# A change to a kernel

A Trainium2 kernel in Tile. Each change is traced through the code before it is run; then its result is given, and at the end why.

## The inputs

From the reference program:

~~~python
kernel_name = 'mk_macaron_d1_jaxref_r4_f21ebb'
_drawn_inputs = setup_inputs
def setup_inputs(seed: int=0):
    np.random.seed(seed)
    _w = jnp.asarray
    def _L0_attn_setup():
        import math
        import jax, jax.numpy as jnp
        import numpy as np
        K_TOP = 8
        D_HEAD = 32
        def causal_topk_adjacency(x, K):
            B, T, D = x.shape
            sim = jnp.einsum('btd,bsd->bts', x, x) / math.sqrt(D)
            causal = jnp.tril(jnp.ones((T, T), dtype=bool), k=-1)
            neg = jnp.finfo(sim.dtype).min
            sim_m = jnp.where(causal[None], sim, neg)
            vals, idx = jax.lax.top_k(sim_m, K)
            valid = (vals > neg).astype(x.dtype)
            b = jnp.arange(B)[:, None, None]
            t = jnp.arange(T)[None, :, None]
            A = jnp.zeros((B, T, T), x.dtype).at[b, t, idx].max(valid)
            return A
        key = jax.random.key(seed)
        ks = jax.random.split(key, 3)
        B, T, D = (2, 1024, 256)
        x = jax.random.normal(ks[0], (B, T, D), dtype=jnp.float32)
        W_q = jax.random.normal(ks[1], (D_HEAD, D), dtype=jnp.float32) * (1.0 / math.sqrt(D))
        W_k = jax.random.normal(ks[2], (D_HEAD, D), dtype=jnp.float32) * (1.0 / math.sqrt(D))
        gain = jnp.ones((D,), dtype=jnp.float32)
        bias = jnp.zeros((D,), dtype=jnp.float32)
        log_mix = jnp.zeros((), dtype=jnp.float32)
        log_scale = jnp.zeros((), dtype=jnp.float32)
        return {'x': x, 'W_q': W_q, 'W_k': W_k, 'gain': gain, 'bias': bias, 'log_mix': log_mix, 'log_scale': log_scale}
    _L0_attn_in = _L0_attn_setup()
    def _L0_ffn_setup():
        import jax, jax.numpy as jnp
        import numpy as np
        DIM = 256
        N_EXPERTS = 8
        D_FF = 512
        TOP_K = 2
        key = jax.random.key(seed)
        ks = jax.random.split(key, 5)
        s = 0.02
        return {'x': jax.random.normal(ks[0], (2, 512, DIM), dtype=jnp.float32), 'gate_w': jax.random.normal(ks[1], (N_EXPERTS, DIM), dtype=jnp.float32) * s, 'w1': jax.random.normal(ks[2], (N_EXPERTS, D_FF, DIM), dtype=jnp.float32) * s, 'w2': jax.random.normal(ks[3], (N_EXPERTS, DIM, D_FF), dtype=jnp.float32) * s, 'w3': jax.random.normal(ks[4], (N_EXPERTS, D_FF, DIM), dtype=jnp.float32) * s}
    _L0_ffn_in = _L0_ffn_setup()
    _d = {'L0_attn_x': _L0_attn_in['x'], 'L0_attn_W_q': _L0_attn_in['W_q'], 'L0_attn_W_k': _L0_attn_in['W_k'], 'L0_attn_gain': _L0_attn_in['gain'], 'L0_attn_bias': _L0_attn_in['bias'], 'L0_attn_log_mix': _L0_attn_in['log_mix'], 'L0_attn_log_scale': _L0_attn_in['log_scale'], 'L0_ffn_gate_w': _L0_ffn_in['gate_w'], 'L0_ffn_w1': _L0_ffn_in['w1'], 'L0_ffn_w2': _L0_ffn_in['w2'], 'L0_ffn_w3': _L0_ffn_in['w3']}
    _x0 = _d['L0_attn_x']
    _d['L0_attn_x'] = jax.random.normal(jax.random.fold_in(jax.random.key(seed), 1), (8, 512, 256), dtype=_x0.dtype)
    del _x0
    return _d
def setup_inputs(seed=0):
    import zlib
    import numpy as np
    out = dict(_drawn_inputs(seed))
    spreads = {'L0_attn_gain': (1.0, 0.2), 'L0_attn_bias': (0.0, 0.1)}
    factors = {'L0_ffn_gate_w': 3.228, 'L0_ffn_w1': 2.873, 'L0_ffn_w2': 2.877, 'L0_ffn_w3': 2.881}
    for name, (base, spread) in spreads.items():
        noise = np.random.default_rng([zlib.crc32(name.encode()), seed]).standard_normal(out[name].shape)
        drawn = base * np.exp(spread * noise) if base else spread * noise
        out[name] = jnp.asarray(drawn.astype(out[name].dtype))
    for name, factor in factors.items():
        out[name] = (out[name] * factor).astype(out[name].dtype)
    return out
~~~

## The kernel

This version passes the check below. Parts that the changes do not touch are left out, as marked.

~~~python
import math
from contextlib import ExitStack, nullcontext
import concourse.bass as bass
import concourse.tile as tile
from concourse import mybir
from concourse.masks import make_identity
from concourse._compat import with_exitstack
F32 = mybir.dt.float32
I32 = mybir.dt.int32
U32 = mybir.dt.uint32
AF = mybir.ActivationFunctionType
ALU = mybir.AluOpType
AX = mybir.AxisListType
PSUM = bass.MemoryType.PSUM
DRAM = bass.MemoryType.DRAM
P = 128
SLOTS = 256
PAD = SLOTS
EPS = 1e-5
NEG = -3.4028234663852886e38
HIT = 3.0e38
MASKED = -1.0e9
# ... lines 23 to 37 left out
):
    nc = tc.nc
    B, T, D = x.shape
    DH = wqT.shape[1]
    E = gwT.shape[1]
    KD = D // P
    FF = wexp.shape[1] // (3 * KD)
    KF = FF // P
    NC = T // P
    NJ = B * NC
    N = B * T
    NH = SLOTS // P
    def most_tiles(m):
        return (2 * m + E * (SLOTS - 1)) // SLOTS
    def least_full(m):
        return max((2 * m - E * (SLOTS - 1) + SLOTS - 1) // SLOTS, 0)
    NT = most_tiles(N)
    NG = NT * NH
    const = ctx.enter_context(tc.tile_pool(name="const", bufs=1))
    dram = ctx.enter_context(tc.tile_pool(name="dram", bufs=1, space=DRAM))
    wpool = ctx.enter_context(tc.tile_pool(name="wpool", bufs=3))
    work = ctx.enter_context(tc.tile_pool(name="work", bufs=2))
    small = ctx.enter_context(tc.tile_pool(name="small", bufs=4))
    route_pool = ctx.enter_context(tc.tile_pool(name="route", bufs=1))
    ps_h = ctx.enter_context(tc.tile_pool(name="ps_h", bufs=3, space=PSUM))
    ps_x = ctx.enter_context(tc.tile_pool(name="ps_x", bufs=1, space=PSUM))
    ps_y = ctx.enter_context(tc.tile_pool(name="ps_y", bufs=1, space=PSUM))
    ps_a = ctx.enter_context(tc.tile_pool(name="ps_a", bufs=3, space=PSUM))
    ident = const.tile([P, P], F32, tag="ident", name="ident")
    make_identity(nc, ident)
    ones = const.tile([P, P], F32, tag="ones", name="ones")
    nc.vector.memset(ones, 1.0)
    zeros = const.tile([P, D], F32, tag="zeros", name="zeros")
    nc.vector.memset(zeros, 0.0)
    before = const.tile([P, P], F32, tag="before", name="before")
# ... lines 73 to 75 left out
    def iota(name, shape, pattern, base=0, channel_multiplier=0):
        t = const.tile(shape, F32, tag=name, name=name)
        nc.gpsimd.iota(
            t, pattern=pattern, base=base, channel_multiplier=channel_multiplier, allow_small_or_imprecise_dtypes=True
        )
        return t
# ... lines 82 to 90 left out
    HALF = B // 2 * NC
    keep = const.tile([P, E, HALF], F32, tag="keep", name="keep")
    nc.vector.memset(keep, 1.0)
    nc.vector.memset(keep[:, :, 0:1], 0.0)
    gw_sb = const.tile([P, KD, E], F32, tag="gw_sb", name="gw_sb")
    nc.scalar.dma_start(gw_sb, gwT.rearrange("(k p) e -> p k e", p=P))
    gmean = const.tile([P, E], F32, tag="gmean", name="gmean")
    pgm = ps_a.tile([P, E], F32, tag="pa", name="pgm")
# ... lines 99 to 101 left out
    gwc = const.tile([P, KD, E], F32, tag="gwc", name="gwc")
    nc.vector.tensor_sub(gwc, gw_sb, gmean.unsqueeze(1).to_broadcast([P, KD, E]))
    wkq_sb = const.tile([P, KD, P // DH, DH], F32, tag="wkq_sb", name="wkq_sb")
    gain_sb = const.tile([P, D], F32, tag="gain_sb", name="gain_sb")
    bias_sb = const.tile([P, D], F32, tag="bias_sb", name="bias_sb")
    mix_in = const.tile([P, 1], F32, tag="mix_in", name="mix_in")
    scale_in = const.tile([P, 1], F32, tag="scale_in", name="scale_in")
    mix = const.tile([P, 1], F32, tag="mix", name="mix")
    rest = const.tile([P, 1], F32, tag="rest", name="rest")
    mix_gain = const.tile([P, D], F32, tag="mix_gain", name="mix_gain")
    scale = const.tile([P, 1], F32, tag="scale", name="scale")
    def load_parameters():
        for n in range(P // DH):
            nc.sync.dma_start(wkq_sb[:, :, n, :], (wqT if n % 2 else wkT).rearrange("(k p) h -> p k h", p=P))
        nc.sync.dma_start(gain_sb, gain.to_broadcast([P, D]))
        nc.sync.dma_start(bias_sb, bias.to_broadcast([P, D]))
        nc.sync.dma_start(mix_in, log_mix.to_broadcast([P, 1]))
        nc.sync.dma_start(scale_in, log_scale.to_broadcast([P, 1]))
    def derive_parameters():
        nc.scalar.activation(mix, mix_in, AF.Sigmoid)
        nc.vector.tensor_scalar(rest, mix, -1.0, 1.0, ALU.mult, ALU.add)
        nc.vector.tensor_scalar(mix_gain, gain_sb, mix, None, ALU.mult)
        sp_abs = const.tile([P, 1], F32, tag="sp_abs", name="sp_abs")
        nc.vector.scalar_tensor_tensor(sp_abs, scale_in, -1.0, scale_in, ALU.mult, ALU.min)
        sp_exp = const.tile([P, 1], F32, tag="sp_exp", name="sp_exp")
        nc.scalar.activation(sp_exp, sp_abs, AF.Exp)
        sp_log = const.tile([P, 1], F32, tag="sp_log", name="sp_log")
        nc.scalar.activation(sp_log, sp_exp, AF.Ln, bias=1.0)
        nc.vector.scalar_tensor_tensor(scale, scale_in, 0.0, sp_log, ALU.max, ALU.add)
        nc.vector.tensor_scalar(scale, scale, 0.01, None, ALU.add)
    first = []
    for i in range(2):
        t = const.tile([P, 2 * P], F32, tag=f"first{i}", name=f"first{i}")
        nc.vector.memset(t[:, P:], -MASKED)
        first.append(t)
    later = const.tile([P, P], F32, tag="later", name="later")
# ... lines 138 to 141 left out
    for i in range(2):
        t = const.tile([P, T], F32, tag=f"queries{i}", name=f"queries{i}")
        nc.vector.memset(t, 0.0)
        queries.append(t)
    def moments(mv, src, chunks, name):
        stats = small.tile([P, NC, 6], F32, tag="stats", name=f"stats_{name}_{chunks[0]}")
        for c in chunks:
            nc.vector.bn_stats(stats[:, c, :], src[:, c, :])
            nc.vector.bn_aggr(mv[:, c, :], stats[:, c, :])
    def inverse_root(y, var, name):
        n = var.shape[-1]
        v = small.tile([P, n], F32, tag="ln_v", name=f"v_{name}")
        nc.vector.tensor_scalar(v, var, EPS, None, ALU.add)
        half = small.tile([P, n], I32, tag="ln_half", name=f"half_{name}")
        nc.vector.tensor_scalar(half, v.bitcast(I32), 1, None, ALU.logical_shift_right)
        guess = small.tile([P, n], I32, tag="ln_guess", name=f"guess_{name}")
        nc.vector.tensor_scalar(guess, half, -1.0, float(0x5F3759DF), ALU.mult, ALU.add)
        last = guess.bitcast(F32)
        for i in range(3):
            if i == 1:
                yield
            a = small.tile([P, n], F32, tag="ln_a", name=f"a{i}_{name}")
            nc.vector.scalar_tensor_tensor(a, last, -0.5, v, ALU.mult, ALU.mult)
            nc.vector.tensor_mul(a, a, last)
            z = y if i == 2 else small.tile([P, n], F32, tag=f"ln_y{i}", name=f"y{i}_{name}")
            nc.vector.scalar_tensor_tensor(z, a, 1.5, last, ALU.add, ALU.mult)
            last = z
    def normalised(src, mv, y, name):
        xn = work.tile([P, NC, D], F32, tag="xn", name=f"xn_{name}", bufs=3)
        for c in range(NC):
            nc.vector.tensor_scalar(
                xn[:, c, :], src[:, c, :], mv[:, c, 0:1], y[:, c : c + 1], ALU.subtract, ALU.mult
            )
        return xn
    def transposed(xn, name):
        xnT = work.tile([P, KD, T], F32, tag="xnT", name=f"xnT_{name}")
        for k in range(KD):
            pt = ps_a.tile([P, 512], F32, tag="pa", name=f"pt_{name}_{k}")
            for c in range(NC):
                nc.tensor.transpose(pt[:, c * P : (c + 1) * P], xn[:, c, k * P : (k + 1) * P], ident)
            nc.scalar.copy(xnT[:, k, :], pt[:, :T])
        return xnT
    class Ffn:
        def __init__(self, name, i):
            self.name, self.row_of = name, row_of[i]
            self.base = PAD + i * N
            def state(tag, shape):
                return const.tile(shape, F32, tag=f"{tag}_{name}", name=f"{tag}_{name}")
# ... lines 190 to 198 left out
            self.tiles = state("tiles", [P, 1])
            for t in (self.count, self.offset, self.table, self.owner, self.done):
                nc.gpsimd.memset(t, 0.0)
        def gates(self, b, columns):
            pg = ps_a.tile([P, NC, E], F32, tag="pa", name=f"pg_{self.name}_{b}")
            for c in range(NC):
                for k in range(KD):
                    nc.tensor.matmul(
                        pg[:, c, :],
                        lhsT=columns[:, k, c * P : (c + 1) * P],
                        rhs=gwc[:, k, :],
                        start=(k == 0),
                        stop=(k == KD - 1),
                    )
            nc.scalar.copy(self.logits[:, :, b * NC : (b + 1) * NC], pg.rearrange("p c e -> p e c"))
    rows_d = dram.tile([PAD + 2 * N, D], F32, tag="rows_d", name="rows_d")
    def clear_rows():
        for t in (rows_d, out):
            nc.sync.dma_start(
                t[:PAD, :].rearrange("(h p) d -> p h d", p=P), zeros.unsqueeze(1).to_broadcast([P, PAD // P, D])
            )
    def seq_rows(t, ffn, b):
        return t[ffn.base + b * T : ffn.base + (b + 1) * T, :].rearrange("(c p) d -> p c d", p=P)
    def ffn_begin(b, src, ffn):
        name = f"{ffn.name}_{b}"
        nc.sync.dma_start(seq_rows(out, ffn, b), src)
        mv = small.tile([P, NC, 2], F32, tag="mv", name=f"mv_{name}")
        columns = transposed(src, name)
        moments(mv, src, range(NC // 2), name)
        yield
        ffn.gates(b, columns)
        moments(mv, src, range(NC // 2, NC), name)
        y = ffn.rstd[:, b * NC : (b + 1) * NC]
        yield
        yield from inverse_root(y, mv[:, :, 1], name)
        yield
        xn = normalised(src, mv, y, name)
        nc.sync.dma_start(seq_rows(rows_d, ffn, b), xn)
        yield
    sizes = {}
    def route(ffn, s0, S, select, times=False):
        name = f"{ffn.name}_{s0}"
        J = S * NC
        ids = most_tiles((s0 + S) * T)
        ng = ids * NH
        js = slice(s0 * NC, s0 * NC + J)
        def rt(shape, tag, dt=F32):
            n = math.prod(shape[1:])
            room = route_pool.tile([P, sizes.setdefault(tag, n)], dt, tag=tag, name=f"{tag}_{name}")
            axes = "abc"[: len(shape) - 1]
            kinds = dict(zip(axes, shape[1:]))
            return room[:, :n].rearrange(f"p ({' '.join(axes)}) -> p {' '.join(axes)}", **kinds)
        def jb(t):
            return t.unsqueeze(1).to_broadcast([P, E, J])
        def eb(t):
            return t.unsqueeze(2).to_broadcast([P, E, J])
        def over_experts(dst, src, op):
            nc.vector.tensor_reduce(dst, src.rearrange("p e j -> p j e"), AX.X, op)
        def flat(t):
            return t.rearrange("p e j -> p (e j)")
        logits = ffn.logits[:, :, js]
        picks, tops = [], []
        left = logits
        for i in range(2):
# ... lines 263 to 272 left out
            if i == 0:
                left = rt([P, E, J], "left")
                nc.vector.scalar_tensor_tensor(left, pick, NEG, logits, ALU.mult, ALU.add)
            picks.append(pick)
            tops.append(top)
# ... lines 278 to 281 left out
        yield
        if not times:
            yield
        pc = ps_a.tile([P, 2, E * J], F32, tag="pa", name=f"pc_{name}")
        for i, lhsT in enumerate((before, ones)):
            nc.tensor.matmul(pc[:, i, :], lhsT=lhsT, rhs=flat(both), start=True, stop=True)
        starts = rt([P, E, J], "starts")
        nc.vector.tensor_copy(starts, keep[:, :, :J])
# ... lines 290 to 293 left out
        upto = rt([P, E, J], "upto")
        nc.vector.tensor_tensor_scan(flat(upto), flat(starts), flat(chunk), 0.0, ALU.mult, ALU.add)
        yield
        place = rt([P, E, J], "place")
        nc.vector.tensor_sub(flat(place), flat(upto), pc[:, 1, :])
        nc.vector.tensor_add(flat(place), flat(place), pc[:, 0, :])
        yield
        rows = rt([P, S + 1, E], "rows")
# ... lines 302 to 309 left out
        tiles = rt([P, S + 1, E], "tiles")
# ... lines 311 to 314 left out
        nc.vector.tensor_sub(opens[:, 1:, :], tiles[:, 1:, :], tiles[:, :S, :])
        opened = rt([P, S + 1, E], "opened")
        nc.vector.tensor_tensor_scan(
            flat(opened), ones[:, : (S + 1) * E], flat(opens), 0.0, ALU.mult, ALU.add
# ... lines 319 to 322 left out
        def by_expert(t):
            return t.rearrange("p s e -> p e s")
# ... lines 325 to 355 left out
        wts = rt([P, 2, J], "wts")
        den = rt([P, J], "den")
        nc.vector.tensor_scalar(den, e2, 1.0, None, ALU.add)
        nc.vector.reciprocal(den, den)
        nc.vector.tensor_scalar(wts[:, 0, :], den, 0.5, None, ALU.mult)
        nc.vector.tensor_mul(wts[:, 1, :], e2, wts[:, 0, :])
        yield
        def spread(t):
            return t.unsqueeze(3).to_broadcast([P, E, S, NC])
        by_seq = place.rearrange("p e (s c) -> p e s c", c=NC)
        dest = rt([P, E, S, NC], "dest")
        nc.vector.tensor_tensor(dest, by_seq, spread(until), ALU.is_ge)
        nc.vector.tensor_mul(dest, dest, spread(diff))
        nc.vector.tensor_add(dest, dest, spread(offs[:, :, :S]))
        nc.vector.scalar_tensor_tensor(dest, dest, float(SLOTS), by_seq, ALU.mult, ALU.add)
        yield
        slot = rt([P, 2, J], "slot", I32)
# ... lines 373 to 386 left out
        nc.vector.tensor_sub(value, ffn.row_of[:, :, js], cell)
        if select.kind != "rest":
            yield
            left_i = rt([P, E], "left_i", I32)
            nc.vector.tensor_scalar(left_i, rows_i[:, S, :], SLOTS - 1, None, ALU.bitwise_and)
            some = rt([P, E], "some")
            nc.vector.tensor_scalar(some, left_i, float(P if select.kind == "last" else SLOTS - 1), None, ALU.is_lt)
            partial = rt([P, E], "partial")
            nc.vector.tensor_add(partial, offs[:, :, S], tiles[:, S, :])
            nc.vector.tensor_mul(partial, partial, some)
            nc.vector.tensor_scalar(partial, partial, -1.0, part_of, ALU.add, ALU.is_equal)
            nc.vector.tensor_reduce(ffn.part, partial, AX.X, ALU.add)
            nc.vector.tensor_tensor(ffn.full, part_of, opened[:, S, E - 1 : E], ALU.is_lt)
            nc.vector.tensor_sub(ffn.full, ffn.full, ffn.part)
        yield
        pl = ps_a.tile([P, 2, ng], F32, tag="pa", name=f"pl_{name}")
        R = 4
        def chunks(t, r):
            return t.rearrange("p i j -> p (i j)")[:, r : r + R].unsqueeze(2)
        def multiply(r, in_lane, put):
            for q in range(R):
                nc.tensor.matmul(
                    pl, lhsT=in_lane[:, q, :], rhs=put[:, q, :, :ng], start=(r + q == 0), stop=(r + q == 2 * J - 1)
                )
        choice = select.choose()
        built = []
        for r in range(0, 2 * J, R):
            if len(built) > 1:
                multiply(*built.pop(0))
            in_lane = small.tile([P, R, P], F32, tag="in_lane", name=f"in_lane_{name}_{r}", bufs=3)
            nc.vector.tensor_tensor(
                in_lane, lane_of.unsqueeze(1).to_broadcast([P, R, P]), chunks(lane, r).to_broadcast([P, R, P]),
                ALU.is_equal,
            )
            in_group = small.tile([P, R, NG], F32, tag="in_group", name=f"in_group_{name}_{r}", bufs=2)
            nc.vector.tensor_tensor(
                in_group[:, :, :ng], group_of[:, :ng].unsqueeze(1).to_broadcast([P, R, ng]),
                chunks(group, r).to_broadcast([P, R, ng]), ALU.is_equal,
            )
            if not times:
                yield
                if built:
                    multiply(*built.pop(0))
            put = small.tile([P, R, 2, NG], F32, tag="put", name=f"put_{name}_{r}", bufs=3)
            (nc.gpsimd if times else nc.vector).tensor_mul(
                put[:, :, 0, :ng], in_group[:, :, :ng], chunks(value, r).to_broadcast([P, R, ng])
            )
            if times:
                for q in range(R):
                    w = wts.rearrange("p i j -> p (i j)")[:, r + q : r + q + 1]
                    nc.scalar.activation(put[:, q, 1, :ng], in_group[:, q, :ng], AF.Copy, scale=w)
            else:
                nc.vector.tensor_mul(put[:, :, 1, :ng], in_group[:, :, :ng], chunks(wts, r).to_broadcast([P, R, ng]))
            built.append((r, in_lane, put))
            next(choice, None)
            yield
        if not times:
            yield
        while built:
            multiply(*built.pop(0))
            if built:
                yield
        yield from choice
        yield
        known = ffn.table[:, :, :ids, :]
        nc.vector.tensor_add(known, known, pl.rearrange("p n (t h) -> p n t h", h=NH))
        yield
        yield from select.give(ids)
    class Select:
        def __init__(self, ffn, s0, p0, p1, kind, others=None):
            self.ffn, self.p0, self.take, self.kind = ffn, p0, p1 - p0, kind
            self.others, self.shared = others, NT - p0 if others else 0
            self.name = f"{ffn.name}_s{s0}"
            self.tokens = self.wslot = self.wrow = self.ends = None
        def rt(self, shape, tag):
            return route_pool.tile(shape, F32, tag=f"sel_{tag}", name=f"{tag}_{self.name}")
        def choose(self):
            ffn, take, name = self.ffn, self.take, self.name
            free = self.rt([P, 2], "free")
            nc.vector.tensor_scalar(free[:, 0:1], ffn.done, -1.0, 1.0, ALU.mult, ALU.add)
            if self.kind != "rest":
                nc.vector.tensor_mul(free[:, 0:1], free[:, 0:1], ffn.full)
            nc.vector.tensor_copy(free[:, 1:2], ffn.part if self.kind == "last" else ffn.done)
            yield
            pk = ps_a.tile([P, 2, 2], F32, tag="pa", name=f"pk_{name}")
            for i, lhsT in enumerate((before, ones)):
                nc.tensor.matmul(pk[:, i, :], lhsT=lhsT, rhs=free, start=True, stop=True)
            yield
            rank = self.rt([P, 2, 2], "rank")
            nc.vector.tensor_copy(rank, pk)
            spot = self.rt([P, 2], "spot")
            if self.kind == "last":
                nc.vector.tensor_add(spot[:, 0:1], rank[:, 0, 1:2], rank[:, 1, 0:1])
                nc.vector.tensor_sub(spot[:, 0:1], spot[:, 0:1], rank[:, 0, 0:1])
                nc.vector.scalar_tensor_tensor(
                    spot[:, 0:1], spot[:, 0:1], free[:, 1:2], rank[:, 0, 0:1], ALU.mult, ALU.add
                )
                nc.vector.tensor_add(free[:, 0:1], free[:, 0:1], free[:, 1:2])
                self.ends = const.tile([P, 2], I32, tag=f"ends_{name}", name=f"ends_{name}")
# ... lines 486 to 488 left out
                )
            elif self.others:
                nc.vector.tensor_scalar(spot[:, 1:2], self.others.ffn.tiles, -float(self.p0), 0.0, ALU.add, ALU.max)
                nc.vector.tensor_add(spot[:, 0:1], rank[:, 0, 0:1], spot[:, 1:2])
            else:
                nc.vector.tensor_copy(spot[:, 0:1], rank[:, 0, 0:1])
            self.visit = self.rt([P, NT], "visit")
            nc.vector.tensor_scalar(
                self.visit[:, :take], tile_of[:, :take], spot[:, 0:1], free[:, 0:1], ALU.is_equal, ALU.mult
            )
            if self.kind == "full":
# ... lines 500 to 502 left out
            self.owners = self.rt([P, P], "owners")
            nc.vector.tensor_scalar(self.owners, ones, ffn.owner, float(P), ALU.mult, ALU.mult)
            yield
            pw = ps_a.tile([P, NT], F32, tag="pa", name=f"pw_{name}")
            nc.tensor.matmul(pw[:, :take], lhsT=self.owners, rhs=self.visit[:, :take], start=True, stop=True)
            yield
            wrow = const.tile([P, take], I32, tag=f"wrow_{name}", name=f"wrow_{name}")
            n = self.shared
            if n:
                nc.vector.tensor_add(wrow[:, :n], pw[:, :n], self.others.wrow[:, self.others.take - n :])
            nc.vector.tensor_scalar(wrow[:, n:], pw[:, n:take], part_of, None, ALU.add)
            self.wrow = wrow
        def give(self, ids):
            ffn, take, name = self.ffn, self.take, self.name
            pT = ps_a.tile([P, 2, NH, P], F32, tag="pa", name=f"pT_{name}")
# ... lines 518 to 524 left out
            po = ps_a.tile([P, 2, NH, take], F32, tag="pa", name=f"po_{name}")
# ... lines 526 to 531 left out
            tokens = const.tile([P, NH, take], I32, tag=f"tokens_{name}", name=f"tokens_{name}")
            wslot = const.tile([P, NH, take], F32, tag=f"wslot_{name}", name=f"wslot_{name}")
# ... lines 534 to 544 left out
    def gather(dst, table, index):
        nc.gpsimd.indirect_dma_start(
            out=dst,
            out_offset=None,
            in_=table,
            in_offset=bass.IndirectOffsetOnAxis(ap=index.bitcast(U32), axis=0),
        )
    class ExpertTile:
        def __init__(self, i, tokens, select, columns):
            self.name, self.i, self.routed, self.columns = f"{select.name}_{i}", i, select, columns
            self.rows_d, self.acc_d = (t[: select.ffn.base + tokens, :] for t in (rows_d, out))
            self.w = None
            self.place = lambda pool, shape, tag, name, **kw: pool.tile(shape, F32, tag=tag, name=name, **kw)
        def fetch_weights(self):
            i, w = self.i, self.place(wpool, [P, 3 * KD * FF], tag="w", name=f"w_{self.name}")
            row = nc.sync.value_load(self.routed.wrow[0:1, i : i + 1], min_val=0, max_val=(E - 1) * P)
            nc.sync.dma_start(w, wexp[bass.ds(row, P), :])
            self.w1 = w[:, : KD * FF].rearrange("p (k f) -> p k f", k=KD)
            self.w3 = w[:, KD * FF : 2 * KD * FF].rearrange("p (k f) -> p k f", k=KD)
            self.w2 = w[:, 2 * KD * FF :].rearrange("p (k d) -> p k d", k=KF)
            self.w = w
        def fetch_rows(self):
            self.rows = []
            for h, c in enumerate(self.columns):
                xr = self.place(wpool, [P, D], tag=f"xr{h}", name=f"xr{h}_{self.name}")
                gather(xr, self.rows_d, self.routed.tokens[:, c : c + 1])
                self.rows.append(xr)
        def turn(self):
            pt = self.place(ps_x, [P, KD, SLOTS], tag="px", name=f"ptx_{self.name}")
            for k in range(KD):
                for h, xr in enumerate(self.rows):
                    nc.tensor.transpose(pt[:, k, h * P : (h + 1) * P], xr[:, k * P : (k + 1) * P], ident)
            self.xT = self.place(work, [P, KD, SLOTS], tag="xT", name=f"xT_{self.name}")
            nc.vector.tensor_copy(self.xT, pt)
        def up(self, f, half=None):
            slots = slice(0, SLOTS) if half is None else slice(half * P, (half + 1) * P)
            if f == 0 and not half:
# ... lines 582 to 595 left out
        def down(self, h):
            if h == 0:
                self.py = self.place(ps_y, [P, NH, D], tag="py", name=f"py_{self.name}")
            for f in range(KF):
                nc.tensor.matmul(
                    self.py[:, h, :],
                    lhsT=self.g[:, f, h * P : (h + 1) * P],
                    rhs=self.w2[:, f, :],
                    start=(f == 0),
                    stop=(f == KF - 1),
                )
        def put(self, h):
            c = slice(self.columns[h], self.columns[h] + 1)
            y = self.place(work, [P, D], tag=f"y{h}", name=f"y{h}_{self.name}", bufs=3)
# ... lines 610 to 619 left out
    def attention(b, x1):
        mv = small.tile([P, NC, 2], F32, tag="mv", name=f"mv_at_{b}")
# ... lines 622 to 624 left out
        y = small.tile([P, NC], F32, tag="ln_y", name=f"y_at_{b}")
# ... lines 626 to 628 left out
        xn = normalised(x1, mv, y, f"at_{b}")
        own = work.tile([P, NC, D], F32, tag="own", name=f"own_{b}")
# ... lines 631 to 636 left out
        pq = ps_a.tile([P, 512], F32, tag="pa", name=f"pq_{b}")
# ... lines 638 to 642 left out
        kq = work.tile([P, T], F32, tag="kq", name=f"kq_{b}")
# ... lines 644 to 648 left out
        after = work.tile([P, D], F32, tag="after", name=f"after_{b}")
# ... lines 650 to 654 left out
        def similar(c):
            W = (c + 1) * P
            rows = slice(c * P, W)
            psim = ps_a.tile([P, 512], F32, tag="pa", name=f"psim_{b}_{c}")
# ... lines 659 to 662 left out
            sim = work.tile([P, T], F32, tag="sim", name=f"sim_{b}_{c}")
# ... lines 664 to 669 left out
        def choose(c):
            W, sim = (c + 1) * P, sims[c]
            top = small.tile([P, 8], F32, tag="top", name=f"top_{b}_{c}")
            nc.vector.max(top, sim[:, :W])
            hit = work.tile([P, T], F32, tag="hit", name=f"hit_{b}_{c}")
            nc.vector.match_replace(hit[:, :W], top, sim[:, :W], HIT)
            nc.vector.tensor_scalar(hit[:, :W], hit[:, :W], HIT, MASKED, ALU.is_lt, ALU.mult)
            if c == 0:
                nc.vector.tensor_tensor(hit[:, :P], hit[:, :P], later, ALU.min)
            hits[c] = hit
        def score(c):
            W, hit = (c + 1) * P, hits[c]
            psc = ps_a.tile([P, 512], F32, tag="pa", name=f"psc_{b}_{c}")
            nc.tensor.matmul(psc[:, :W], lhsT=q[:, c * P : W], rhs=kq[:, :W], start=True, stop=True)
            sc = first[b % 2] if c == 0 else work.tile([P, W], F32, tag=f"sc{c}", name=f"sc_{b}_{c}")
            nmax = small.tile([P, 1], F32, tag=f"nmax{c}", name=f"nmax_{b}_{c}")
            nc.vector.tensor_tensor_reduce(
                sc[:, :W], hit[:, :W], psc[:, :W], -1.0, HIT, ALU.add, ALU.min, nmax
            )
            scores[c] = sc, nmax
        def exponential(c):
            W = max(c + 1, 2) * P
            sc, nmax = scores[c]
            ex = work.tile([P, T], F32, tag="ex", name=f"ex_{b}_{c}")
            tot = small.tile([P, 1], F32, tag=f"tot{c}", name=f"tot_{b}_{c}")
            nc.scalar.activation(ex[:, :W], sc[:, :W], AF.Exp, bias=nmax, scale=-1.0, accum_out=tot)
            exs[c] = ex, tot
        def turn(c):
            W = max(c + 1, 2) * P
            if c == 0:
                ex, tot = exs[c]
                nc.vector.scalar_tensor_tensor(tot, ex[:, P : P + 1], float(T - 2 * P), tot, ALU.mult, ALU.add)
            pt = ps_a.tile([P, 512], F32, tag="pa", name=f"pte_{b}_{c}")
            for s in range(W // P):
                nc.tensor.transpose(pt[:, s * P : (s + 1) * P], exs[c][0][:, s * P : (s + 1) * P], ident)
            exT = work.tile([P, T], F32, tag="exT", name=f"exT_{b}_{c}")
            nc.vector.tensor_scalar(exT[:, :W], pt[:, :W], 0.0, None, ALU.max)
            exTs[c] = exT
        def message(c):
            W = max(c + 1, 2) * P
            pm = ps_a.tile([P, 512], F32, tag="pa", name=f"pm_{b}_{c}")
            for s in range(W // P):
                nc.tensor.matmul(
                    pm[:, :D],
                    lhsT=exTs[c][:, s * P : (s + 1) * P],
                    rhs=after if c == 0 and s == 1 else xn[:, s, :],
                    start=(s == 0),
                    stop=(s == W // P - 1),
                )
            part = small.tile([P, 1], F32, tag="part", name=f"part_{b}_{c}")
            nc.vector.reciprocal(part, exs[c][1])
            nc.vector.tensor_scalar(part, part, 0.0, rest, ALU.max, ALU.mult)
            msg = work.tile([P, D], F32, tag="msg", name=f"msg_{b}_{c}")
            nc.vector.scalar_tensor_tensor(msg, pm[:, :D], part, gain_sb, ALU.mult, ALU.mult)
            nc.vector.tensor_add(own[:, c, :], own[:, c, :], msg)
        steps = (similar, choose, score, exponential, turn, None, message)
        for j in range(NC + len(steps) - 1):
            for lag in (1, 3, 6, 4, 2, 0):
                if 0 <= j - lag < NC:
                    steps[lag](j - lag)
            yield
        finishing.append((b, finish(b, x1, own)))
    def finish(b, x1, own):
        while place != KF - 1:
            yield
        nc.scalar.activation(own, own, AF.Gelu)
        yield
        yield
        while age < 6:
            yield
        for c in range(0, NC, 2):
            part = slice(c, c + 2)
            nc.vector.scalar_tensor_tensor(x1[:, part, :], own[:, part, :], scale, x1[:, part, :], ALU.mult, ALU.add)
            yield
        yield
        yield from ffn_begin(b, x1, second)
    first_ffn, second = Ffn("f1", 0), Ffn("f2", 1)
    AHEAD = 3
    HALF_B = B // 2
    FIRST = 6
    assert FIRST <= least_full(HALF_B * T)
    begin = Select(first_ffn, 0, 0, FIRST, "full")
    others = Select(first_ffn, HALF_B, FIRST, NT, "rest")
    def first_complete(n):
        return max(most_tiles(n * T), FIRST + E)
    EARLY = NT - HALF_B - 1
    routes, later_tiles = {}, []
    s0, p0 = 0, EARLY
    for s1, p1 in ((3, EARLY + 6), (5, EARLY + 14), (7, EARLY + 20), (B, 2 * NT)):
        assert s1 == B or p1 - NT <= least_full(s1 * T)
        select = Select(second, s0, p0, p1, "last" if s1 == B else "full", None if s0 else others)
        routes[s1] = (second, s0, s1 - s0, select)
        later_tiles += [ExpertTile(i, s1 * T, select, (i, p1 - p0 + i)) for i in range(p1 - p0)]
        s0, p0 = s1, p1
    tiles = [ExpertTile(i, HALF_B * T, begin, (i, FIRST + i)) for i in range(FIRST)]
    tiles += [ExpertTile(i, N, others, (i, NT - FIRST + i)) for i in range(EARLY - FIRST)]
    tiles += later_tiles
    room = FF * 3 // T
    columns = []
    for b in range(B):
        if b % room == 0:
            w = wpool.tile([P, 3 * KD * FF], F32, tag="w", name=f"columns_{b}")
        columns.append(
            w[:, b % room * KD * T : (b % room + 1) * KD * T].rearrange("p (k t) -> p k t", k=KD)
        )
    xin, mv_x, shifts = [], [], [None] * B
    for i in range(2):
        mv_x.append(small.tile([P, HALF_B * NC, 2], F32, tag="mv_x", name=f"mv_x_{i}", bufs=2))
    ON_DVE = (0, 1, B - 2, B - 1)
    def load(b):
        tag, bufs = ("x1", 3) if HALF_B <= b < B - 1 else ("xin", 4)
        xb = work.tile([P, NC, D], F32, tag=tag, name=f"xin_{b}", bufs=bufs)
        nc.sync.dma_start(xb, x[b].rearrange("(c p) d -> p c d", p=P))
        xin.append(xb)
    def chunks_of(b):
        i = b % HALF_B * NC
        return slice(i, i + NC)
    def stats(b, chunks=range(NC)):
        mv = mv_x[b // HALF_B][:, chunks_of(b)]
        if b in ON_DVE:
            moments(mv, xin[b], chunks, f"x_{b}")
        else:
            for c in chunks:
                junk = small.tile([P, D], F32, tag="silu", name=f"junk_{b}_{c}")
                nc.scalar.activation(junk, xin[b][:, c, :], AF.Copy, scale=-1.0 / D, accum_out=mv[:, c, 0:1])
            for c in chunks:
                junk = small.tile([P, D], F32, tag="silu", name=f"squares_{b}_{c}")
                nc.scalar.activation(junk, xin[b][:, c, :], AF.Square, bias=mv[:, c, 0:1], accum_out=mv[:, c, 1:2])
    def keep_rows(b):
        nc.sync.dma_start(seq_rows(out, first_ffn, b), xin[b])
    def deviation(half):
        mv, y = mv_x[half], first_ffn.rstd[:, half * HALF_B * NC : (half + 1) * HALF_B * NC]
        on_act = [b for b in range(half * HALF_B, (half + 1) * HALF_B) if b not in ON_DVE]
        act = slice(on_act[0] % HALF_B * NC, (on_act[-1] % HALF_B + 1) * NC)
        nc.vector.tensor_scalar(mv[:, act, 1], mv[:, act, 1], 1.0 / D, None, ALU.mult)
        yield from inverse_root(y, mv[:, :, 1], f"x_{half}")
        shift = small.tile([P, HALF_B * NC], F32, tag="shift", name=f"shift_{half}", bufs=2)
        nc.vector.scalar_tensor_tensor(shift, mv[:, :, 0], -1.0, y, ALU.mult, ALU.mult)
        nc.vector.tensor_mul(shift[:, act], mv[:, act, 0], y[:, act])
        shifts[half] = shift
    def normalise(b, chunks=range(NC), on_dve=False):
        shift = shifts[b // HALF_B][:, chunks_of(b)]
        if chunks[0] == 0:
            normal[b] = work.tile([P, NC, D], F32, tag="xn", name=f"xn_f1_{b}", bufs=3)
        xn = normal[b]
        for c in chunks:
            y = first_ffn.rstd[:, b * NC + c : b * NC + c + 1]
            if on_dve:
                nc.vector.tensor_scalar(xn[:, c, :], xin[b][:, c, :], y, shift[:, c : c + 1], ALU.mult, ALU.add)
            else:
                nc.scalar.activation(xn[:, c, :], xin[b][:, c, :], AF.Identity, bias=shift[:, c : c + 1], scale=y)
        if chunks[-1] == NC - 1:
            nc.sync.dma_start(seq_rows(rows_d, first_ffn, b), xn)
    normal = {}
    def gates(b):
        first_ffn.gates(b, columns[b])
    routing = [
        route(first_ffn, 0, HALF_B, begin, times=True), route(first_ffn, HALF_B, HALF_B, others, times=True)
    ]
    def half():
        next(routing[0], None)
    def ready(half):
        for _ in deviation(half):
            pass
    def opening():
        for b in (HALF_B, HALF_B + 1):
            for c in range(NC):
                stats(b, (c,))
                stats(b + 2, (c,))
                yield
            keep_rows(b)
            keep_rows(b + 2)
        yield from deviation(1)
        yield
        for b in (HALF_B, HALF_B + 1):
            for c in range(0, NC, 2):
                normalise(b, (c, c + 1))
                normalise(b + 2, (c, c + 1), True)
                yield
    with tc.manual_schedule():
        def load_columns(b):
            nc.sync.dma_start(columns[b].rearrange("p k t -> p (k t)"), xT[b].rearrange("p k t -> p (k t)"))
        for b in range(HALF_B):
            load_columns(b)
            load(b)
        clear_rows()
        for b in range(HALF_B, B):
            load_columns(b)
            if b < B - 1:
                load(b)
        load_parameters()
        gates(0)
        gates(1)
        gates(2)
        stats(0)
        stats(1)
        gates(3)
        stats(2)
        stats(3)
        for b in range(HALF_B):
            keep_rows(b)
        for _ in range(6):
            half()
        ready(0)
        half()
        half()
        for b in range(HALF_B):
            normalise(b)
            gates(HALF_B + b)
            half()
        load(B - 1)
        while routing[0].gi_frame is not None:
            if begin.wrow is not None and tiles[0].w is None:
                tiles[0].fetch_weights()
            half()
        routing.pop(0)
        derive_parameters()
    WAIT = 2
    waiting = []
    finishing = []
    ended = 0
    at = 0
    age = 6
    def begun():
        nonlocal age
        for b in range(B):
            while not waiting or waiting[0][0] > at:
                yield
            age = 0
            yield from attention(b, waiting.pop(0)[1])
    attending = begun()
    apart = const.tile([P, 1], F32, tag="apart", name="apart")
    def finish_on():
        nonlocal ended
        if finishing:
            b, steps = finishing[0]
            next(steps, None)
            if steps.gi_frame is None:
                finishing.pop(0)
                ended = b + 1
                if ended in routes:
                    routing.append(route(*routes[ended]))
    def route_on():
        if sides <= 3:
            return
        for _ in range(2 if shifts[1] is not None and others.tokens is None else 1):
            if routing and next(routing[0], None) is None and routing[0].gi_frame is None:
                routing.pop(0)
    place = 0
    opening_on = opening()
    opened = False
    sides = 0
    def side(i):
        nonlocal place, age, opened, sides
        sides += 1
        place, age = i, age + 1
        opened = next(opening_on, True)
        route_on()
        finish_on()
        next(attending, None)
    fetched = 0
    def fetch(last):
        nonlocal fetched
        while fetched < min(last + 1, len(tiles)) and tiles[fetched].routed.tokens is not None:
            if tiles[fetched].w is None:
                tiles[fetched].fetch_weights()
            tiles[fetched].fetch_rows()
            fetched += 1
    def complete_rows(k):
        nonlocal loaded
        while loaded < B and k + 1 >= first_complete(loaded + 1) and loaded < ended + 3:
            x1 = work.tile([P, NC, D], F32, tag="x1", name=f"x1_{loaded}", bufs=3)
            load = nc.sync.dma_start(x1, seq_rows(out, first_ffn, loaded))
            tc.add_to_no_dep_group("complete rows", load.ins)
            waiting.append((max(first_complete(loaded + 1) - 1 + WAIT, k + 1), x1))
            loaded += 1
    loaded = 0
    WHOLE = EARLY + (2 * N - E * P) // SLOTS
    SOME = EARLY + 2 * N // SLOTS
    HALVES = NT + (2 * N + E * (P - 1)) // SLOTS
    with tc.manual_schedule():
        fetch(AHEAD - 1)
        tiles[0].turn()
        for at, t in enumerate(tiles[:WHOLE]):
            for f in range(KF):
                t.up(f)
                if f + 1 < KF:
                    side(f)
            while fetched <= at + 1:
                fetch(at + 1)
                if fetched <= at + 1:
# ... lines 961 to 965 left out
            t.down(1)
            add = t.put(0)
            if fetched == at + AHEAD and tiles[fetched].routed.wrow is not None and tiles[fetched].w is None:
                tiles[at + AHEAD].fetch_weights()
            nc.gpsimd.memset(apart, 0.0)
            other = t.put(1)
            tc.declare_no_dep(other.ins, add.ins, reason="other rows")
            fetch(at + AHEAD)
            complete_rows(at)
            side(KF + 1)
    assert not routing and not finishing and next(attending, None) is None and attending.gi_frame is None
    ends = [
        nc.values_load(select.ends[0:1, i : i + 1], min_val=0, max_val=2 * NT) for i in range(2)
    ]
    rooms = {}
    BACK = {"w": 3, "xr0": 3, "xr1": 3, "xT": 2, "px": 1, "g": 2, "ph": 3, "silu": 4, "py": 1, "y0": 3, "y1": 3}
    def place(pool, shape, tag, name, **kw):
        known = rooms.setdefault(tag, [])
        if len(known) < BACK[tag]:
            known.append(pool.tile(shape, F32, tag=tag, name=name, **kw))
        else:
            known.append(known[-BACK[tag]])
        return known[-1]
    for t in tiles[WHOLE:]:
        t.place = place
    for i in range(BACK["y1"]):
        place(work, [P, D], tag="y1", name=f"y1_{i}", bufs=3)
    adds = {}
    def half_tile(at, h):
        t = tiles[at]
        with tc.manual_schedule():
            if h == 0:
                fetch(at + AHEAD - 1)
            for f in range(KF):
                t.up(f, h)
            if h == 0 and at + 1 < len(tiles):
                tiles[at + 1].turn()
            t.down(h)
# ... lines 1004 to 1008 left out
    def from_here(at):
        if at == len(tiles):
            return
        with tc.If(ends[1] > at) if at >= SOME else nullcontext():
            half_tile(at, 0)
            if at < HALVES:
                with tc.If(ends[0] > at):
                    half_tile(at, 1)
            from_here(at + 1)
# ... lines 1018 to 1030 left out
):
# ... lines 1032 to 1034 left out
    def up(w):
        e, f, d = w.shape
        return np.asarray(w).transpose(0, 2, 1).reshape(e, d // P, P, f).transpose(0, 2, 1, 3).reshape(e * P, -1)
# ... lines 1038 to 1053 left out
    args = [
        nc.dram_tensor(k, a.shape, mybir.dt.from_np(a.dtype), kind="ExternalInput").ap() for k, a in arrays.items()
    ]
    args.append(nc.dram_tensor("out_0", (PAD + 2 * b * t, d), F32, kind="ExternalOutput").ap())
# ... lines 1058 to 1062 left out
~~~

## The check

Each version is built for the chip and then run in the instruction-level simulator with its race detector on. The run must end, and the outputs must be finite and agree with the reference within bounds. A version can fail by a data race, a semaphore race, a deadlock, NaN or inf, wrong values, a read of memory that it has not written, or a refusal by the build. The simulator fills memory that was never written with NaN and refuses most reads of bytes that still belong to an earlier tile. Tile gives a tile its slot at its first write; tiles of one tag take their slots in the order in which the code first writes them, while other ready work may be reordered; a deadlock over slots is found when the kernel is built.

## Change 1, to the kernel above

~~~diff
--- before.py
+++ after.py
@@ -236,7 +236,7 @@
         nc.sync.dma_start(seq_rows(rows_d, ffn, b), xn)
         yield
     sizes = {}
-    def route(ffn, s0, S, select, times=False):
+    def route(ffn, s0, S, select, times=False, share=False):
         name = f"{ffn.name}_{s0}"
         J = S * NC
         ids = most_tiles((s0 + S) * T)
@@ -431,12 +431,12 @@
             (nc.gpsimd if times else nc.vector).tensor_mul(
                 put[:, :, 0, :ng], in_group[:, :, :ng], chunks(value, r).to_broadcast([P, R, ng])
             )
-            if times:
+            if share:
                 for q in range(R):
                     w = wts.rearrange("p i j -> p (i j)")[:, r + q : r + q + 1]
                     nc.scalar.activation(put[:, q, 1, :ng], in_group[:, q, :ng], AF.Copy, scale=w)
             else:
-                nc.vector.tensor_mul(put[:, :, 1, :ng], in_group[:, :, :ng], chunks(wts, r).to_broadcast([P, R, ng]))
+                (nc.gpsimd if times else nc.vector).tensor_mul(put[:, :, 1, :ng], in_group[:, :, :ng], chunks(wts, r).to_broadcast([P, R, ng]))
             built.append((r, in_lane, put))
             next(choice, None)
             yield
@@ -775,7 +775,7 @@
     xin, mv_x, shifts = [], [], [None] * B
     for i in range(2):
         mv_x.append(small.tile([P, HALF_B * NC, 2], F32, tag="mv_x", name=f"mv_x_{i}", bufs=2))
-    ON_DVE = (0, 1, B - 2, B - 1)
+    ON_DVE = range(HALF_B)
     def load(b):
         tag, bufs = ("x1", 3) if HALF_B <= b < B - 1 else ("xin", 4)
         xb = work.tile([P, NC, D], F32, tag=tag, name=f"xin_{b}", bufs=bufs)
@@ -799,91 +799,95 @@
         nc.sync.dma_start(seq_rows(out, first_ffn, b), xin[b])
     def deviation(half):
         mv, y = mv_x[half], first_ffn.rstd[:, half * HALF_B * NC : (half + 1) * HALF_B * NC]
-        on_act = [b for b in range(half * HALF_B, (half + 1) * HALF_B) if b not in ON_DVE]
-        act = slice(on_act[0] % HALF_B * NC, (on_act[-1] % HALF_B + 1) * NC)
-        nc.vector.tensor_scalar(mv[:, act, 1], mv[:, act, 1], 1.0 / D, None, ALU.mult)
+        if half:
+            nc.vector.tensor_scalar(mv[:, :, 1], mv[:, :, 1], 1.0 / D, None, ALU.mult)
         yield from inverse_root(y, mv[:, :, 1], f"x_{half}")
         shift = small.tile([P, HALF_B * NC], F32, tag="shift", name=f"shift_{half}", bufs=2)
-        nc.vector.scalar_tensor_tensor(shift, mv[:, :, 0], -1.0, y, ALU.mult, ALU.mult)
-        nc.vector.tensor_mul(shift[:, act], mv[:, act, 0], y[:, act])
+        nc.vector.scalar_tensor_tensor(shift, mv[:, :, 0], 1.0 if half else -1.0, y, ALU.mult, ALU.mult)
         shifts[half] = shift
-    def normalise(b, chunks=range(NC), on_dve=False):
+    def normalise(b, chunks=range(NC)):
         shift = shifts[b // HALF_B][:, chunks_of(b)]
         if chunks[0] == 0:
             normal[b] = work.tile([P, NC, D], F32, tag="xn", name=f"xn_f1_{b}", bufs=3)
         xn = normal[b]
         for c in chunks:
             y = first_ffn.rstd[:, b * NC + c : b * NC + c + 1]
-            if on_dve:
-                nc.vector.tensor_scalar(xn[:, c, :], xin[b][:, c, :], y, shift[:, c : c + 1], ALU.mult, ALU.add)
-            else:
-                nc.scalar.activation(xn[:, c, :], xin[b][:, c, :], AF.Identity, bias=shift[:, c : c + 1], scale=y)
+            nc.scalar.activation(xn[:, c, :], xin[b][:, c, :], AF.Identity, bias=shift[:, c : c + 1], scale=y)
         if chunks[-1] == NC - 1:
             nc.sync.dma_start(seq_rows(rows_d, first_ffn, b), xn)
     normal = {}
     def gates(b):
         first_ffn.gates(b, columns[b])
-    routing = [
-        route(first_ffn, 0, HALF_B, begin, times=True), route(first_ffn, HALF_B, HALF_B, others, times=True)
+    halves = [
+        route(first_ffn, 0, HALF_B, begin, times=True),
+        route(first_ffn, HALF_B, HALF_B, others, times=True, share=True),
     ]
-    def half():
-        next(routing[0], None)
+    def half(i):
+        next(halves[i], None)
     def ready(half):
         for _ in deviation(half):
             pass
     def opening():
-        for b in (HALF_B, HALF_B + 1):
-            for c in range(NC):
-                stats(b, (c,))
-                stats(b + 2, (c,))
+        for b in range(HALF_B, B):
+            for c in range(0, NC, 2):
+                normalise(b, (c, c + 1))
                 yield
             keep_rows(b)
-            keep_rows(b + 2)
-        yield from deviation(1)
-        yield
-        for b in (HALF_B, HALF_B + 1):
-            for c in range(0, NC, 2):
-                normalise(b, (c, c + 1))
-                normalise(b + 2, (c, c + 1), True)
-                yield
+    steps = [
+        [(gates, 0)],
+        [(stats, 0), (gates, 1)],
+        [(stats, 1), (gates, 2)],
+        [(stats, 2), (gates, 3)],
+        [(half, 0), (stats, 3), (gates, 4)],
+        [(half, 0), (stats, 4)],
+        [(half, 0), (stats, 5)],
+        [(half, 0), (gates, 5)],
+        [(ready, 0), (half, 0)],
+        [(half, 0)],
+        [(half, 0)],
+        [(half, 0), (gates, 6)],
+        [(half, 0), (normalise, 0), (load, B - 1)],
+        [(half, 0), (gates, 7), (normalise, 1)],
+        [(half, 0), (normalise, 2)],
+        [(half, 0), (normalise, 3)],
+        [(half, 0), (half, 1), (stats, 6)],
+        [(half, 0), (half, 1)],
+        [(half, 0), (half, 1), (stats, 7)],
+        [(half, 0), (half, 1)],
+        [(half, 0), (half, 1)],
+        [(half, 0), (half, 1)],
+        [(half, 0), (half, 1)],
+        [(half, 0), (ready, 1), (half, 1)],
+        [(half, 0), (half, 1)],
+        [(half, 0), (half, 1)],
+        [(half, 0), (half, 1)],
+        [(half, 0), (half, 1)],
+    ]
     with tc.manual_schedule():
         def load_columns(b):
             nc.sync.dma_start(columns[b].rearrange("p k t -> p (k t)"), xT[b].rearrange("p k t -> p (k t)"))
         for b in range(HALF_B):
             load_columns(b)
-            load(b)
+            if b:
+                load(b - 1)
+        load(HALF_B - 1)
         clear_rows()
         for b in range(HALF_B, B):
             load_columns(b)
             if b < B - 1:
                 load(b)
         load_parameters()
-        gates(0)
-        gates(1)
-        gates(2)
-        stats(0)
-        stats(1)
-        gates(3)
-        stats(2)
-        stats(3)
+        for step in steps:
+            for f, b in step:
+                f(b)
         for b in range(HALF_B):
             keep_rows(b)
-        for _ in range(6):
-            half()
-        ready(0)
-        half()
-        half()
-        for b in range(HALF_B):
-            normalise(b)
-            gates(HALF_B + b)
-            half()
-        load(B - 1)
-        while routing[0].gi_frame is not None:
+        while halves[0].gi_frame is not None:
             if begin.wrow is not None and tiles[0].w is None:
                 tiles[0].fetch_weights()
-            half()
-        routing.pop(0)
+            half(0)
         derive_parameters()
+    routing = [halves[1]]
     WAIT = 2
     waiting = []
     finishing = []
@@ -910,18 +914,13 @@
                 if ended in routes:
                     routing.append(route(*routes[ended]))
     def route_on():
-        if sides <= 3:
-            return
-        for _ in range(2 if shifts[1] is not None and others.tokens is None else 1):
-            if routing and next(routing[0], None) is None and routing[0].gi_frame is None:
-                routing.pop(0)
+        if routing and next(routing[0], None) is None and routing[0].gi_frame is None:
+            routing.pop(0)
     place = 0
     opening_on = opening()
     opened = False
-    sides = 0
     def side(i):
-        nonlocal place, age, opened, sides
-        sides += 1
+        nonlocal place, age, opened
         place, age = i, age + 1
         opened = next(opening_on, True)
         route_on()
~~~

### Trace

1. Hunks in order.
- `route` gains `share`. The `put[:, q, 1]` product goes to ScalarE if `share`, otherwise to GpSimd if `times`, otherwise to VectorE.
- `ON_DVE` becomes `range(HALF_B)`, that is 0..3.
- `deviation` scales the variance for half 1 only, and the sign of `shift` depends on the half.
- `normalise` loses its VectorE form.
- `routing` becomes `halves`, with `half(i)`.
- `opening` only normalises and keeps rows.
- A `steps` table orders gates, stats, halves, `ready`, `normalise` and `load(B - 1)`.
- `keep_rows` for 0..3 now follows that table.
- `route_on` loses its `sides` gate and its double advance.

2. Product hunk. For the first half, `in_group`, `wts` and `put` are SBUF tiles, so a GpSimd `tensor_mul` touches no PSUM. The inputs are F32 with a broadcast, as in the neighbouring GpSimd product. Later routes on `second` leave both flags False and use VectorE as before. Closed.

3. Statistics. B = 8, T = 512, D = 256, NC = 4, HALF_B = 4. For b = 0..3, `moments` writes mean and variance, and shift = mean * -1.0 * y. For b = 4..7, the Copy with `scale=-1.0 / D` accumulates the negative mean. Square with that bias accumulates the sum of squared deviations, which `if half:` scales by 1/D. Then shift = mv0 * 1.0 * y is already -mean*y. Both agree with Identity(x*y + shift), so the signs are right.

4. Gates against halves. `half(0)` first runs in row 4, after `gates` 0..3 in rows 0..3. `half(1)` first runs in row 16, after `gates` 4..7 in rows 4, 7, 11 and 13. The `logits` columns each route reads are written first. Closed.

5. Can two routes share a `route_pool` with `bufs=1`? `half(0)` is called in rows 4..27, 24 times, and `half(1)` in rows 16..27, 12 times, so route 1 trails by 12 segments. Let W be the segment that writes `wts`. By the printed yields, for route 0 (kind "full"), `dest` is in W+1, `slot` and `value` in W+2, `partial` in W+3, and the eight builds in W+4..W+11. By these, the last read of `wts`, `lane`, `group` and `value` is in W+11. Route 1 writes `wts` in its own W, issued after route 0's W+12. Those printed reuses come after the old tile's last read. Reads in left-out lines cannot be checked.

6. PSUM tag "pa", three slots. Route 0's `pl` lives from its first `multiply` to the `known` add. By the printed yields, route 1's `pc` lives from its segment 2 to at least segment 3, and one `pk` or `pw` may be live beside them. That is three. The last `gates` is in row 13, before `half(1)` begins. No excess follows from printed lines, although left-out lines may extend `pc`.

7. Is `rstd` of half 1 ready for `e2`? `half(1)` runs in rows 16..22, seven times, before `ready(1)` in row 23. The earlier code ran six segments before `ready(0)`. In the earlier second half, sides 4..9 also gave six before the deviation finished at side 10. The line forming `e2` is left out, as are any yields around it, so whether segment 7 reads `rstd` stays undecided. This is a possible fault only.

8. Input tiles. `load` gives tag "xin" with `bufs=4` to b = 0..3 and b = 7, and tag "x1" with `bufs=3` to b = 4..6. Tiles `xin_0`..`xin_3` fill all four xin slots at the start. `xin_7` is the fifth of its tag, first written by `nc.sync.dma_start(xb, x[b]...)`, so it must take a slot that one of 0..3 has released.

9. When is `xin_0` released? Its readers are `moments` in row 1, `normalise(0)` in row 12, and `keep_rows(0)`, which is `nc.sync.dma_start(seq_rows(out, first_ffn, b), xin[b])`. A tile is released after all its accessors. The table has `[(half, 0), (normalise, 0), (load, B - 1)]` in row 12. The loop `for b in range(HALF_B): keep_rows(b)` stands after all the rows. So `load(7)` precedes `keep_rows(0)` in the code, and both are issued by `nc.sync`.

10. Could another slot serve `load(7)`? At row 12, `xin_1`, `xin_2` and `xin_3` also have their `normalise` (rows 13..15) and their `keep_rows` ahead. None of the four slots is free or becomes free before the `keep_rows` loop. In the old code `keep_rows(0..3)` came before `load(B - 1)`, as did the four `normalise` calls, so the slot could be released.

11. Does anything move `keep_rows(0)` ahead of `load(7)`? Both lie inside `with tc.manual_schedule():`, whose name and use point to written order on each queue. Then sync holds `load(7)`, waiting for the release of an xin slot, with the releasing store queued behind it. That is a cycle: load(7) -> release of xin_0 -> keep_rows(0) -> load(7) on the sync queue. `stats(7)` in row 18 would wait too. If the builder may hoist a ready DMA past a blocked one, `keep_rows(0)` could be issued first, since it needs only the loaded tile and the `out` rows. Some doubt stays.

12. Remaining reordering. `normal[b]` uses tag "xn" with three slots, and each `rows_d` store follows its four chunks, so the fourth tile waits only on an earlier store. Tag "w" has three slots for `columns`, and the first is released after `gates(0..2)`, before `tiles[0].fetch_weights()`. Both close.

13. Opening. Four sequences with two calls each make eight sides to normalise 4..7, and `keep_rows(4..7)` follow. `fetch` needs `others.tokens`. Route 1 has had 12 segments and its printed part still includes most of its eight builds, the drain, the table add and `give`. The gathers of the second half are therefore traced after the `rows_d` stores. `keep_rows(7)` falls on the call after the eighth, and `complete_rows` for sequence 7 comes much later. Closed.

14. Names. `routing = [halves[1]]` is bound before `finish_on` and `route_on` use it. `sides` is removed at every printed use. `steps` inside `finish_on` and `attention` is local. No unbound name is visible.

15. Weighing. The `rstd` order of step 7 is only possible. The slot cycle of steps 8 to 11 follows from printed lines if the manual schedule keeps written order, and the builder meets it before any value is computed. A deadlock over the xin slots is the forecast.

Verdict before the run: it deadlocks (chance of passing: 14 in 100).

### Result

The version deadlocked.

~~~text
DeadlockException: Deadlock detected!
Tile xin_7_447 (needed by I-448, InstDMACopy from kernel.py::782) is waiting for a slot of tag 'xin' of pool 'work' (bufs=4); all of that tag's slots are held by xin_0_184, xin_1_187, xin_2_190, xin_3_192.
If the tiles on a line above must be live at the same time, raise bufs= for their tag or give some of them another tag.
  line 1057, in kernel: with tile.TileContext(nc) as tc:
~~~

## Trying a fix

Steps 8 to 11 found this: `xin_7` finds the four `xin` slots held by `xin_0` to `xin_3`, whose `keep_rows` stores are written after `load(B - 1)`. Those stores must precede the table; storing before row 12 keeps the new step order and four buffers.

~~~diff
--- before.py
+++ after.py
@@ -878,9 +878,9 @@
                 load(b)
         load_parameters()
+        for b in range(HALF_B):
+            keep_rows(b)
         for step in steps:
             for f, b in step:
                 f(b)
-        for b in range(HALF_B):
-            keep_rows(b)
         while halves[0].gi_frame is not None:
             if begin.wrow is not None and tiles[0].w is None:
~~~

The stores need only the loaded tiles and rows of `out` apart from the cleared ones. At `load(B - 1)` the last reader of `xin_0`, `normalise(0)`, is also already written, so one slot can be released. The risk left is what the deadlock hid: seven segments of `half(1)` come before `ready(1)`, one more than in the passing kernel, and the two routes overlap over `pa` and `route_pool`. A pass is more likely than not. Chance of passing: 73 in 100.

The patched version passed the check.

The run confirms that the slot cycle is gone and that no second fault stops the check; the patched version was not run on a chip. The patch cures the fault and gives up only the late place of the four stores. "Those stores must precede the table" is too strong: `keep_rows(0)` alone ahead of `load(B - 1)` frees a slot. The doubt about `ready(1)` produced no failure.

## Why change 1 failed

A tile holds its slot until its last reader, a store to DRAM included, and under the manual schedule written order was not changed to rescue the load. The rule comes from the message and the code.

In the kernel before the change, all the `keep_rows` and `normalise` calls for the first half stood before `load(B - 1)`, which protected the same `bufs=4`.

On a chip. The build stops while the instructions are being ordered, so no program exists and nothing reaches a chip.

The trace in hindsight. The forecast of a deadlock was right, for the right cause. Steps 8 to 11 decided it.

Step 13 rests on left-out lines: "still includes most of its eight builds". Printed yields alone put the first build in segment 7, so 12 segments would make six builds and leave two. Only unseen yields could leave most.

Step 11's doubt is settled: the builder did not hoist the store. Step 7's doubt is settled by the patched version, which keeps the same seven segments before `ready(1)` and passes. Steps 5 and 6 were limited to printed lines, and that version showed no fault there.

To carry over. When a change moves the first write of a tile whose tag has all its slots taken, or moves a use of a tile that holds one of those slots, list every use of the tiles holding them, stores back to DRAM included. Under a manual schedule, confirm that, for at least one of those tiles, no use is written behind that first write on the same engine, and none depends on that write or on work behind it.
